# A change to a kernel

A Trainium2 kernel in raw Bass. Each change is traced through the code before it is run; then its result is given, and at the end why.

## The inputs

From the reference program:

~~~python
kernel_name = 'mk_vit_tower_d2_tok_img512_r4_e273f9'
~~~

The reference program's inputs, by name, type and shape:

~~~text
x: float32 [128, 2, 104, 104]
L0_tok_gamma: float32 [10, 104, 104]
L0_tok_beta: float32 [10, 104, 104]
L0_tok_W: float32 [128, 10, 8, 8]
L0_tok_b: float32 [128]
L0_attn_positions: float32 [256, 128]
L0_attn_scales: float32 [256]
L0_attn_values: float32 [256, 128]
L0_attn_W_out: float32 [128, 128]
L0_attn_b_out: float32 [128]
L0_ffn_weight: float32 [128, 128]
L1_ffn_router_w: float32 [64, 128]
L1_ffn_bias: float32 [64]
L1_ffn_shared_w_gate: float32 [2, 64, 128]
L1_ffn_shared_w_up: float32 [2, 64, 128]
L1_ffn_shared_w_down: float32 [2, 128, 64]
L1_ffn_w_gate: float32 [64, 64, 128]
L1_ffn_w_up: float32 [64, 64, 128]
L1_ffn_w_down: float32 [64, 128, 64]
~~~

## The kernel

This version passes the check below. Parts that the changes do not touch are left out, as marked.

~~~python
from contextlib import ExitStack
import concourse.bass as bass
from concourse import mybir
ALU = mybir.AluOpType
ACT = mybir.ActivationFunctionType
AX = mybir.AxisListType
F32 = mybir.dt.float32
BF16 = mybir.dt.bfloat16
I32 = mybir.dt.int32
U32 = mybir.dt.uint32
RMAX = bass.bass_isa.ReduceOp.max
B, CH, S, PATCH, HP = 128, 2, 104, 8, 4
NI = S // PATCH
T = NI * NI
D = 128
# ... lines 16 to 18 left out
TG = 4
# ... lines 20 to 51 left out
def after(eng, sem, value):
    if not isinstance(value, int) or value > 0:
        eng.wait_ge(sem, value)
# ... lines 55 to 96 left out
    def do(i, u):
        third, m = (u - late) % 3, (u - late) // 3
        c = 2 * m + (third == 2)
        for kind, lag, fn in parts:
            if kind == 'b':
                g = period * i + (u - lag)
                if not isinstance(g, int) or 0 <= g < nb:
                    fn(g, (u - lag) % 2, 3 * i + (u - lag) // 2)
            elif third != 1:
                g = 4 * i + (c - lag)
                if not isinstance(g, int) or r_first <= g < r_stop:
                    fn(g, (c - lag) % 4, i + (c - lag) // 4)
    longest = max([lag for kind, lag, fn in parts if kind == 'r'])
    stretch(eng, begin, end, place_of(max(r_first + longest, 4 + longest), late), min(nb, place_of(r_stop, late)),
            period, do)
def halves(fn):
    return lambda g, slot, rnd: fn(g, slot % 2, 2 * rnd + slot // 2)
def tiles_of(g, total=T):
    return min(TG, total - TG * g) if isinstance(g, int) else TG
def build(nc, io):
    def dram(name, shape):
        return nc.dram_tensor(name, shape, F32, kind="Internal").ap()
    h1d = dram("h1d", (B, T, D))
    h3d = dram("h3d", (N, D))
    h4d = dram("h4d", (N, D))
    ytk = dram("ytk", (128 * (NY + SPILL_Y), D))
    gbd = nc.dram_tensor("gbd", (18, T * D), BF16, kind="Internal").ap()
    xed = dram("xed", (ZR + 128 * (1 + SPILL_X), XW))
    out = io["out"].rearrange("b t d -> (b t) d")
    with ExitStack() as ctx:
        def sb(name, shape, dt=F32, c=ctx):
            return c.enter_context(nc.sbuf_tensor(name, shape, dt))
        def sem(name):
            return ctx.enter_context(nc.semaphore(name))
        bank = [ctx.enter_context(nc.psum_tensor(f"bank{i}", [128, 512], F32)) for i in range(4)]
        wide = [ctx.enter_context(nc.psum_tensor(f"wide{i}", [128, 1024], F32)) for i in range(2)]
        ident = sb("ident", [128, 128])
        identb = sb("identb", [128, 128], BF16)
        ones = sb("ones", [128, 128])
        onesb = sb("onesb", [128, 128], BF16)
        before = sb("before", [128, 128])
        beforeb = sb("beforeb", [128, 128], BF16)
        eps_ln = sb("eps_ln", [128, 1])
        tenth = sb("tenth", [128, 1])
        wq = sb("wq", [128, 128], BF16)
        fscale = sb("fscale", [128, 4])
        mur = sb("mur", [128, B, 2, 2])
        front(nc, io, sb, bank, wide, dict(
            ident=ident, identb=identb, ones=ones, onesb=onesb, before=before, beforeb=beforeb,
            eps_ln=eps_ln, tenth=tenth, wq=wq, fscale=fscale, mur=mur), h1d, gbd, ytk)
        back(nc, io, sb, sem, bank, wide, dict(
            ident=ident, identb=identb, ones=ones, onesb=onesb, before=before, beforeb=beforeb,
            wq=wq, fscale=fscale, mur=mur, eps_ln=eps_ln), h1d, h3d, h4d, xed, ytk, out)
def front(nc, io, sb0, bank, wide, c, h1d, gbd, ytk):
    used = []
    def sem(name):
        used.append(nc.alloc_semaphore(name=name))
        return used[-1]
    with ExitStack() as ctx:
        def sb(name, shape, dt=F32):
            return sb0(name, shape, dt, ctx)
        ident, ones, onesb = c["ident"], c["ones"], c["onesb"]
        H = sb("H", [128, T * D])
        img = H[:, 0:CH * S * S].rearrange("p (c r w) -> p c r w", c=CH, r=S)
        tok = H[:, :].rearrange("p (t d) -> p t d", d=D)
        w5 = sb("w5", [128, NCTX, D])
        gam = sb("gam", [128, T, NCTX])
        bet = sb("bet", [128, T, NCTX])
        tokb = sb("tokb", [1, D])
        post = sb("post", [128, NN])
        possq = sb("possq", [128, NN])
        psqr = sb("psqr", [1, NN])
        psq_parts = sb("psq_parts", [1, 3, NN], BF16)
        psq3 = sb("psq3", [3, NN], BF16)
        valt = sb("valt", [128, NN])
        wot = sb("wot", [128, D])
        bout = sb("bout", [1, D])
        v2 = sb("v2", [128, 2, D])
        scb = sb("scb", [128, NN])
        wffn = sb("wffn", [128, D])
# ... lines 177 to 182 stand in the diff
        mstdT = sb("mstdT", [18, 128], BF16)
        eps_tok = sb("eps_tok", [128, 1])
        tiny = sb("tiny", [128, 1])
        gbs = sb("gbs", [128, 2, 2, D])
        gparts = sb("gparts", [128, 2, 6, D], BF16)
        xs = sb("xs", [128, 2, TG, NCTX, 128])
        weff = sb("weff", [128, 2, TG, NCTX, 128])
        gbx = sb("gbx", [18, 2, TG * D], BF16)
        bst = sb("bst", [128, TG, 6])
        mv = sb("mv", [128, 2, TG, 2])
        std = sb("std", [128, 2, TG])
        rs0 = sb("rs0", [128, 2, TG])
        vr = sb("vr", [128, TG])
        xsq = sb("xsq", [128, 2, TG])
        xh = sb("xh", [128, 2, TG, D])
        xT = sb("xT", [128, TG, D])
        big = sb("big", [128, 6 * TG * NN])
        d2, lnr, rr = (big[:, i * TG * NN:(i + 1) * TG * NN].rearrange("p (j n) -> p j n", j=TG) for i in range(3))
        lg = big[:, 3 * TG * NN:5 * TG * NN].rearrange("p (s j n) -> p s j n", s=2, j=TG)
        mn = sb("mn", [128, 2, TG])
        zz = sb("zz", [128, 2, TG])
        rz = sb("rz", [128, TG])
        eT = big[:, 5 * TG * NN:6 * TG * NN].rearrange("p (j d) -> p j d", d=128)
        bst1 = sb("bst1", [128, TG, 6])
        mvs = sb("mvs", [128, TG, 2])
        mv1 = sb("mv1", [128, T, 2])
        hmax = sb("hmax", [128, T])
        hmin = sb("hmin", [128, T])
        hstd = sb("hstd", [128, T])
        am = sb("am", [128, 8])
        am2 = sb("am2", [128, 2])
        qtmp = sb("qtmp", [128, D])
        qm = sb("qm", [128, D])
        zeros = sb("zeros", [128, 384])
        ytz = ytk[0:128 * NY, :].rearrange("(p n) d -> p (n d)", p=128)
        s_img = [sem(f"s_img{i}") for i in range(4)]
        s_zero = sem("s_zero")
        yt_zero = sem("yt_zero")
        s_w = sem("s_w")
        s_first = sem("s_first")
        s_gpart = sem("s_gpart")
        s_pq = sem("s_pq")
        s_const = sem("s_const")
        s_fix = sem("s_fix")
        s_vc = sem("s_vc")
        s_sq = sem("s_sq")
        s_sh = sem("s_sh")
        s_var = sem("s_var")
        s_mstd = sem("s_mstd")
        s_mT = sem("s_mT")
        s_gb = sem("s_gb")
        s_gbs = sem("s_gbs")
        s_gbo = sem("s_gbo")
        s_psq = sem("s_psq")
# ... lines 237 to 242 stand in the diff
                sp.dma_start(H[:, i * w:(i + 1) * w], io["ximg"][:, i * w:(i + 1) * w]).then_inc(s_img[i], 16)
            image(0)
            for dst, src in ((w5, "w5"), (gam, "gam"), (bet, "bet")):
                sp.dma_start(dst[:, :, :], io[src]).then_inc(s_first, 16)
            sp.dma_start(tokb[:, :], io["tokb"]).then_inc(s_first, 16)
            for i in range(1, 4):
                image(i)
            for dst, src in ((post, "post"), (valt, "valt"), (wot, "wot"), (bout, "bout"), (wffn, "wffn")):
                sp.dma_start(dst[:, :], io[src]).then_inc(s_w, 16)
            sp.dma_start(scb[:, :], io["scales"].partition_broadcast(128)).then_inc(s_w, 16)
        def store_rows(sp):
            sp.wait_ge(s_gpart, 5)
            for i in range(3):
                rows = gbd[6 * i:6 * i + 6, :].rearrange("r (p d) -> p r d", d=D)
                for half, (p0, m) in enumerate(((0, 128), (128, T - 128))):
                    sp.dma_start(rows[p0:p0 + m], gparts[0:m, half, :, :]).then_inc(s_gbo, 16)
            sp.wait_ge(s_gbo, 96)
        def store_squares(sp):
            sp.wait_ge(s_psp, 5)
            for k in range(3):
                sp.dma_start(psq3[k:k + 1, :], psq_parts[:, k, :]).then_inc(s_ps3, 16)
        def constants(g):
            g.memset(c["ident"][:, :], 0.0).then_inc(s_const, 1)
            g.memset(c["before"][:, :], 0.0).then_inc(s_const, 1)
            g.memset(c["ones"][:, :], 1.0).then_inc(s_const, 1)
            g.memset(c["onesb"][:, :], 1.0).then_inc(s_const, 1)
            g.memset(c["eps_ln"][:, :], LN_EPS).then_inc(s_const, 1)
            g.memset(c["tenth"][:, :], 0.1).then_inc(s_const, 1)
            g.memset(eps_tok[:, :], TOK_EPS).then_inc(s_const, 1)
            g.memset(tiny[:, :], TINY).then_inc(s_const, 1)
            g.memset(gbs[:, :, :, :], 0.0).then_inc(s_const, 1)
            g.memset(zeros[:, :], 0.0).then_inc(s_zero, 1)
            g.memset(c["mur"][:, :, :, :], 0.0).then_inc(s_zero, 1)
            g.wait_ge(s_const, 9)
            g.affine_select(out=ident[:, :], in_=ident[:, :], compare_op=ALU.not_equal, fill=1.0, base=0,
                            pattern=[[-1, 128]], channel_multiplier=1).then_inc(s_fix, 1)
            g.affine_select(out=c["before"][:, :], in_=c["before"][:, :], compare_op=ALU.is_ge, fill=1.0,
                            base=0, pattern=[[-1, 128]], channel_multiplier=1).then_inc(s_fix, 1)
            g.wait_ge(s_fix, 2)
            g.tensor_copy(c["identb"][:, :], ident[:, :]).then_inc(s_fix, 1)
            g.tensor_copy(c["beforeb"][:, :], c["before"][:, :]).then_inc(s_fix, 1)
            g.wait_ge(s_fix, 4)
        def split_rows(g):
            g.wait_ge(s_gbs, 2)
            for k in range(3):
                part_k = gparts[:, :, 2 * k:2 * k + 2, :]
                g.tensor_copy(part_k, gbs[:, :, :, :]).then_inc(s_gpart, 1)
                if k < 2:
                    g.wait_ge(s_gpart, 2 * k + 1)
                    g.tensor_tensor(gbs[:, :, :, :], gbs[:, :, :, :], part_k, ALU.subtract).then_inc(s_gpart, 1)
                    g.wait_ge(s_gpart, 2 * k + 2)
        def split_squares(g):
            g.wait_ge(s_pq, 1)
            for k in range(3):
                g.tensor_copy(psq_parts[:, k, :], psqr[:, :]).then_inc(s_psp, 1)
                if k < 2:
                    g.wait_ge(s_psp, 2 * k + 1)
                    g.tensor_tensor(psqr[:, :], psqr[:, :], psq_parts[:, k, :], ALU.subtract).then_inc(s_psp, 1)
                    g.wait_ge(s_psp, 2 * k + 2)
        EDGES = [img[:, :, :, w0:w0 + HP] for w0 in (0, S - HP)] + [img[:, :, r0:r0 + HP, :] for r0 in (0, S - HP)]
        CORNERS = [img[:, :, r0:r0 + HP, w0:w0 + HP] for w0 in (0, S - HP) for r0 in (0, S - HP)]
        def weigh(v, link, base, dst):
            link(v.tensor_reduce(part[:, 30:31], part[:, base:base + 4], AX.X, ALU.add))
            link(v.tensor_reduce(part[:, 31:32], part[:, base + 4:base + 8], AX.X, ALU.add))
            link(v.tensor_reduce(part[:, 32:33], part[:, base + 8:base + 12], AX.X, ALU.add))
            link(v.scalar_tensor_tensor(part[:, 33:34], part[:, 30:31], 5.0, part[:, 32:33], ALU.mult, ALU.add))
            link(v.scalar_tensor_tensor(dst, part[:, 31:32], -2.0, part[:, 33:34], ALU.mult, ALU.add))
        def statistics(v):
            count = [0]
            def link(ins):
                count[0] += 1
                ins.then_inc(s_vc, 1)
                v.wait_ge(s_vc, count[0])
            w = CH * S * S // 4
            for i in range(4):
                v.wait_ge(s_img[i], 16)
                link(v.tensor_reduce(part[:, i:i + 1], H[:, i * w:(i + 1) * w], AX.X, ALU.add))
                if i == 0:
                    v.tensor_scalar(part[:, 60:61], part[:, 0:1], -1.0 / w, None, ALU.mult).then_inc(s_sh, 1)
                    v.wait_ge(s_sh, 1)
# ... lines 323 to 336 left out
            v.reciprocal(rstd[:, :], mstd[:, 1:2]).then_inc(s_mstd, 1)
# ... lines 338 to 346 left out
        def squares(a):
# ... lines 348 to 351 left out
            for i in range(4):
# ... lines 353 to 359 left out
                a.activation(big[:, 0:w], H[:, i * w:(i + 1) * w], ACT.Square, bias=part[:, 60:61],
                             accum_out=part[:, 16 + i:17 + i]).then_inc(s_sq, 1)
                a.wait_ge(s_sq, i + 1)
            for i, view in enumerate(EDGES + CORNERS):
                _, rows, cols = view.shape[1:]
                a.activation(big[:, 0:CH * rows * cols].rearrange("p (c r w) -> p c r w", c=CH, r=rows), view, ACT.Square,
                             bias=part[:, 60:61], accum_out=part[:, 20 + i:21 + i]).then_inc(s_sq, 1)
                a.wait_ge(s_sq, 5 + i)
            a.wait_ge(s_w, 96)
            a.activation(possq[:, :], post[:, :], ACT.Square).then_inc(s_psq, 1)
            a.wait_ge(s_psq, 1)
            a.activation(post[:, :], post[:, :], ACT.Copy, scale=-2.0).then_inc(s_psq, 1)
# ... lines 372 to 374 left out
            a.activation(mstd[:, 1:2], part[:, 44:45], ACT.Sqrt, bias=eps_tok[:, :]).then_inc(s_mstd, 1)
# ... lines 376 to 406 left out
        conv_done = sem("conv_done")
        h0_ready = sem("h0_ready")
        bn0 = sem("bn0")
        mv0 = sem("mv0")
        std0 = sem("std0")
        rs0_ready = sem("rs0_ready")
        vr_ready = sem("vr_ready")
        xsq_ready = sem("xsq_ready")
        xh_ready = sem("xh_ready")
# ... lines 416 to 430 left out
        out_done = sem("out_done")
        rz_ready = sem("rz_ready")
        h1_ready = sem("h1_ready")
        bn1 = sem("bn1")
        mvs_ready = sem("mvs_ready")
        mv1_ready = sem("mv1_ready")
        s_end = sem("s_end")
        s_std1 = sem("s_std1")
        s_am = sem("s_am")
        s_amall = sem("s_amall")
        s_rs1 = sem("s_rs1")
        s_mrT = sem("s_mrT")
        s_mur = sem("s_mur")
        psY = [bank[0], bank[1]]
        psT, psO = bank[2], bank[3]
        psD, psE = wide
        with nc.Block() as block:
            @block.sync
            def _(sp):
                begin_sp(sp)
                def load_x(g, slot, rnd):
                    nj = tiles_of(g)
                    after(sp, conv_done, g - 1)
                    sp.dma_start(xs[:, slot, 0:nj, :, :], io["xcol"][:, bass.ds(TG * g, nj), :, :])\
                        .then_inc(xs_in[slot], 16)
                def load_gb(g, slot, rnd):
                    nj = tiles_of(g)
                    sp.dma_start(gbx[:, slot, 0:nj * D], gbd[:, bass.ds(TG * D * g, nj * D)])\
                        .then_inc(gb_in[slot], 16)
                def clear(g, slot, rnd):
                    nj = tiles_of(g)
                    sp.dma_start(ytz[:, bass.ds(TG * TOPK * D * g, nj * TOPK * D)].rearrange("p (j n) -> p j n", n=384),
                                 zeros[:, :].unsqueeze(1).to_broadcast([128, 2 * nj, 384])).then_inc(yt_zero, 16)
                def store(g, slot, rnd):
                    nj = tiles_of(g)
                    sp.wait_ge(h1_ready, g + 1)
                    sp.dma_start(h1d[:, bass.ds(TG * g, nj), :], tok[:, bass.ds(TG * g, nj), :])\
                        .then_inc(h1_out[slot], 16)
                for g in range(2):
                    load_x(g, g, 0)
                store_rows(sp)
                for g in range(2):
                    load_gb(g, g, 0)
                store_squares(sp)
                sp.wait_ge(s_zero, 2)
                pipeline(sp, 0, GA, [(0, load_x), (0, load_gb), (2, clear), (7, store)], begin=2)
                sp.wait_ge(yt_zero, 16 * GA)
                sp.wait_ge(h1_out[0], 16 * (-(-GA // 2)))
                sp.wait_ge(h1_out[1], 16 * (GA // 2))
            @block.gpsimd
            def _(p):
                constants(p)
                p.wait_ge(s_first, 64)
                def fold(g, slot, rnd):
                    nj = tiles_of(g)
                    after(p, conv_done, g - 1)
                    for j in range(nj):
                        for k0, k1 in ((0, 3), (3, NCTX)):
                            ins = p.tensor_tensor(
                                weff[:, slot, j, k0:k1, :], w5[:, k0:k1, :],
                                gam[:, bass.ds(TG * g + j, 1), k0:k1].rearrange("p o c -> p (o c)").unsqueeze(2)
                                .to_broadcast([128, k1 - k0, 128]), ALU.mult)
                    ins.then_inc(weff_ready, 1)
                def scale(g, slot, rnd):
                    nj = tiles_of(g)
                    p.wait_ge(r_ready, g + 1)
                    after(p, lg_ready, g)
                    p.tensor_tensor(lnr[:, 0:nj, :], rr[:, 0:nj, :],
                                    scb[:, :].unsqueeze(1).to_broadcast([128, nj, NN]), ALU.mult).then_inc(rs_ready, 1)
                fold(0, 0, 0)
                split_rows(p)
                split_squares(p)
                fold(1, 1, 0)
                p.wait_ge(s_w, 96)
                pipeline(p, 0, GA, [(0, fold), (3, scale)], begin=2)
                p.wait_ge(s_am, 1)
                p.partition_all_reduce(am[:, 0:2], am2[:, :], 128, RMAX).then_inc(s_amall, 1)
            @block.tensor
            def _(pe):
                def conv_x(g, slot, rnd):
# ... lines 511 to 516 stand in the diff
                                      start=(j == 0 and k == 0), stop=False)
                def conv_gb(g, slot, rnd):
                    nj = tiles_of(g)
                    pe.wait_ge(gb_in[slot], 16 * (rnd + 1))
                    pe.matmul(psY[slot][:, 0:nj * D], mstdT[:, :], gbx[:, slot, 0:nj * D], start=False, stop=True)\
                        .then_inc(conv_done, 1)
                def turn(g, slot, rnd):
                    pe.wait_ge(xh_ready, g + 1)
                    after(pe, xT_ready, g)
                    for j in range(tiles_of(g)):
                        last = pe.transpose(psT[:, j * 128:(j + 1) * 128], xh[:, slot, j, :], ident[:, :])
                    last.then_inc(xt_done, 1)
                def cross(g, slot, rnd):
                    pe.wait_ge(xT_ready, g + 1)
                    after(pe, d2_ready, g)
                    pe.wait_ge(s_ps3, 48)
                    nj = tiles_of(g)
                    for j in range(0, nj, 2):
                        m = min(2, nj - j)
                        for i in range(j, j + m):
                            pe.matmul(psD[:, i * NN:(i + 1) * NN], xT[:, i, :], post[:, :], start=(i == j), stop=False)
                        last = pe.matmul(psD[:, j * NN:(j + m) * NN], onesb[0:3, :],
                                         psq3[:, :].unsqueeze(1).to_broadcast([3, m, NN]), start=False, stop=True)
                    last.then_inc(cross_done, 1)
                def turn_probs(g, slot, rnd):
                    pe.wait_ge(ex_ready, g + 1)
                    after(pe, eT_ready, g)
                    for j in range(tiles_of(g)):
                        for a in range(2):
                            last = pe.transpose(psE[:, (2 * j + a) * 128:(2 * j + a + 1) * 128],
                                                lg[:, slot, j, a * 128:(a + 1) * 128], ident[:, :])
                    last.then_inc(et_done, 1)
                def mix(g, slot, rnd):
                    pe.wait_ge(eT_ready, g + 1)
                    after(pe, h1_ready, g)
                    for j in range(tiles_of(g)):
                        for a in range(2):
                            last = pe.matmul(psO[:, j * D:(j + 1) * D], eT[:, 2 * j + a, :], v2[:, a, :],
                                             start=(a == 0), stop=(a == 1))
                    last.then_inc(out_done, 1)
                row_terms(pe)
                mixed_values(pe)
                position_squares(pe)
                conv_x(0, 0, 0)
                turn_moments(pe)
                pe.wait_ge(s_mT, 2)
                conv_gb(0, 0, 0)
                conv_x(1, 1, 0)
                conv_gb(1, 1, 0)
                turn(0, 0, 0)
                pipeline(pe, 0, GA, [(2, cross), (4, turn_probs), (0, conv_x), (0, conv_gb), (1, turn), (4, mix)], begin=2)
                pe.wait_ge(xT_ready, GA)
                pe.wait_ge(s_rs1, 1)
                for half, (t0, m) in enumerate(zip((0, HALF[0]), HALF)):
                    pe.transpose(psT[0:m, half * 128:(half + 1) * 128], hmin[:, t0:t0 + m], ident[:, :])
                    last = pe.transpose(psT[0:m, (2 + half) * 128:(3 + half) * 128], mv1[:, t0:t0 + m, 0], ident[:, :])
                last.then_inc(s_mrT, 1)
            @block.scalar
            def _(a):
                def copy_h0(g, slot, rnd):
                    a.wait_ge(conv_done, g + 1)
                    nj = tiles_of(g)
                    a.activation(tok[:, bass.ds(TG * g, nj), :], psY[slot][:, 0:nj * D].rearrange("p (j d) -> p j d", d=D),
                                 ACT.Copy, scale=rstd[:, 0:1]).then_inc(h0_ready, 1)
# ... lines 581 to 591 stand in the diff
                    nj = tiles_of(g)
                    a.activation(xT[:, 0:nj, :].rearrange("p j d -> p (j d)"), psT[:, 0:nj * D], ACT.Copy).then_inc(xT_ready, 1)
                def distance(g, slot, rnd):
                    nj = tiles_of(g)
                    a.wait_ge(xsq_ready, g + 1)
                    a.wait_ge(cross_done, g + 1)
                    after(a, lg_ready, g)
                    for j in range(nj):
                        last = a.activation(d2[:, j, :], psD[:, j * NN:(j + 1) * NN], ACT.Relu, bias=xsq[:, slot, j:j + 1])
                    last.then_inc(d2_ready, 1)
                    a.wait_ge(d2_ready, g + 1)
                    a.activation(lnr[:, 0:nj, :], d2[:, 0:nj, :], ACT.Ln, bias=tiny[:, :]).then_inc(lnd_ready, 1)
                    a.wait_ge(lnd_ready, g + 1)
                    a.activation(d2[:, 0:nj, :], lnr[:, 0:nj, :], ACT.Exp, scale=0.5).then_inc(dist_ready, 1)
                def inverse(g, slot, rnd):
                    nj = tiles_of(g)
                    a.wait_ge(dist_ready, g + 1)
                    after(a, lg_ready, g)
                    a.activation(lnr[:, 0:nj, :], d2[:, 0:nj, :], ACT.Ln, bias=c["tenth"][:, :]).then_inc(ln_ready, 1)
                    a.wait_ge(ln_ready, g + 1)
                    a.activation(rr[:, 0:nj, :], lnr[:, 0:nj, :], ACT.Exp, scale=-1.0).then_inc(r_ready, 1)
                def probs(g, slot, rnd):
                    a.wait_ge(mn_ready, g + 1)
                    after(a, rz_ready, g - 1)
                    for j in range(tiles_of(g)):
                        last = a.activation(lg[:, slot, j, :], lg[:, slot, j, :], ACT.Exp, scale=-1.0,
                                            bias=mn[:, slot, j:j + 1], accum_out=zz[:, slot, j:j + 1])
                    last.then_inc(ex_ready, 1)
                def copy_eT(g, slot, rnd):
                    nj = tiles_of(g)
                    a.wait_ge(et_done, g + 1)
                    after(a, out_done, g)
                    a.activation(eT[:, 0:2 * nj, :].rearrange("p j d -> p (j d)"), psE[:, 0:nj * 256], ACT.Copy)\
                        .then_inc(eT_ready, 1)
                squares(a)
                a.wait_ge(s_psq, 3)
                a.activation(psqr[:, :], wide[1][0:1, 0:NN], ACT.Copy).then_inc(s_pq, 1)
# ... lines 629 to 634 stand in the diff
                a.activation(hstd[:, :], mv1[:, :, 1], ACT.Sqrt, bias=c["eps_ln"][:, :]).then_inc(s_std1, 1)
            @block.vector
            def _(v):
                def stats(src, dst6, dst2, nj, done6, done2, g):
                    for j in range(nj):
                        last = v.bn_stats(dst6[:, j, :], src(j))
                    last.then_inc(done6, 1)
                    v.wait_ge(done6, g + 1)
                    v.nop(nofuse=True)
                    for j in range(nj):
# ... lines 645 to 659 stand in the diff
                                           ALU.mult, ALU.mult).then_inc(vr_ready, 1)
                    v.wait_ge(vr_ready, g + 1)
                    v.tensor_tensor(xsq[:, slot, 0:nj], vr[:, 0:nj], rs0[:, slot, 0:nj], ALU.mult).then_inc(xsq_ready, 1)
                def correct(g, slot, rnd):
                    nj = tiles_of(g)
                    v.wait_ge(r_ready, g + 1)
                    v.scalar_tensor_tensor(d2[:, 0:nj, :], d2[:, 0:nj, :], 0.1, rr[:, 0:nj, :], ALU.add, ALU.mult)\
                        .then_inc(t_ready, 1)
                def logits(g, slot, rnd):
                    nj = tiles_of(g)
                    v.wait_ge(t_ready, g + 1)
                    v.wait_ge(rs_ready, g + 1)
                    after(v, et_done, g - 1)
                    v.scalar_tensor_tensor(lg[:, slot, 0:nj, :], d2[:, 0:nj, :], 2.0, lnr[:, 0:nj, :],
                                           ALU.subtract, ALU.mult).then_inc(lg_ready, 1)
                    v.wait_ge(lg_ready, g + 1)
                    v.tensor_reduce(mn[:, slot, 0:nj], lg[:, slot, 0:nj, :], AX.X, ALU.min).then_inc(mn_ready, 1)
                def residual(g, slot, rnd):
                    nj = tiles_of(g)
                    v.wait_ge(ex_ready, g + 1)
# ... lines 680 to 685 stand in the diff
                    last.then_inc(h1_ready, 1)
                def stats1(g, slot, rnd):
                    nj = tiles_of(g)
                    v.wait_ge(h1_ready, g + 1)
                    here = tok[:, bass.ds(TG * g, nj), :]
                    v.tensor_reduce(hmax[:, bass.ds(TG * g, nj)], here, AX.X, ALU.max)
                    v.tensor_reduce(hmin[:, bass.ds(TG * g, nj)], here, AX.X, ALU.min)
                    stats(lambda j: tok[:, bass.ds(TG * g + j, 1), :].rearrange("p o d -> p (o d)"), bst1,
                          lambda j: mvs[:, j, :], nj, bn1, mvs_ready, g)
                    v.wait_ge(mvs_ready, g + 1)
                    v.tensor_reduce(mv1[:, bass.ds(TG * g, nj), :], mvs[:, 0:nj, :].unsqueeze(3), AX.X, ALU.max)\
                        .then_inc(mv1_ready, 1)
                statistics(v)
                pipeline(v, 0, GA, [(3, correct), (1, stats0), (3, logits), (1, normalise0), (5, residual),
                                    (5, stats1)])
                count = [0]
                s_vf = s_end
                def link(ins):
                    count[0] += 1
                    ins.then_inc(s_vf, 1)
                    v.wait_ge(s_vf, count[0])
                v.wait_ge(mv1_ready, GA)
                link(v.tensor_tensor(hmax[:, :], hmax[:, :], mv1[:, :, 0], ALU.subtract))
                link(v.tensor_tensor(hmin[:, :], mv1[:, :, 0], hmin[:, :], ALU.subtract))
                link(v.tensor_tensor(hmax[:, :], hmax[:, :], hmin[:, :], ALU.max))
                v.wait_ge(s_std1, 1)
                link(v.reciprocal(hmin[:, :], hstd[:, :]))
                v.nop(nofuse=True).then_inc(s_rs1, 1)
                link(v.tensor_tensor(hmax[:, :], hmax[:, :], hmin[:, :], ALU.mult))
                link(v.tensor_reduce(am2[:, 0:1], hmax[:, :], AX.X, ALU.max))
                link(v.tensor_reduce(am[:, 2:3], wffn[:, :], AX.X, ALU.max))
                link(v.tensor_reduce(am[:, 3:4], wffn[:, :], AX.X, ALU.min))
                link(v.tensor_scalar(am[:, 3:4], am[:, 3:4], -1.0, None, ALU.mult))
                v.tensor_tensor(am2[:, 1:2], am[:, 2:3], am[:, 3:4], ALU.max).then_inc(s_am, 1)
                v.wait_ge(s_amall, 1)
                link(v.tensor_scalar(am[:, 0:2], am[:, 0:2], 1e-12, None, ALU.max))
                link(v.reciprocal(am[:, 4:6], am[:, 0:2]))
                link(v.tensor_scalar(am[:, 6:8], am[:, 4:6], FP8_MAX, None, ALU.mult))
                link(v.tensor_copy(c["fscale"][:, 0:1], am[:, 6:7]))
                link(v.tensor_tensor(am[:, 2:3], am[:, 0:1], am[:, 1:2], ALU.mult))
                link(v.tensor_scalar(c["fscale"][:, 1:2], am[:, 2:3], 1.0 / FP8_MAX / FP8_MAX, None, ALU.mult))
                quantise(v, link, wffn[:, :], am[:, 7:8], qtmp[:, :], qm[:, :], c["wq"][:, :])
                v.wait_ge(s_mrT, 1)
                v.wait_ge(s_zero, 2)
                mur = c["mur"]
                for half, m in enumerate(HALF):
                    link(v.tensor_scalar(mur[0:m, :, half, 0], psT[0:m, half * 128:(half + 1) * 128],
                                         c["fscale"][0:m, 0:1], None, ALU.mult))
                for half, m in enumerate(HALF):
                    v.scalar_tensor_tensor(mur[0:m, :, half, 1], psT[0:m, (2 + half) * 128:(3 + half) * 128], -1.0,
                                           mur[0:m, :, half, 0], ALU.mult, ALU.mult).then_inc(s_mur, 1)
                v.wait_ge(s_mur, 2)
    nc.clear_and_free_semaphores(used)
    nc.all_engine_barrier()
def quantise(v, link, src, scale, tmp, mag, dst):
    link(v.tensor_scalar(tmp, src, scale, FP8_MAX, ALU.mult, ALU.min))
    link(v.tensor_scalar(mag.bitcast(I32), tmp.bitcast(I32), 0x7F800000, None, ALU.bitwise_and))
    link(v.tensor_scalar(mag, mag, MINEXP, ROUND, ALU.max, ALU.mult))
    link(v.scalar_tensor_tensor(tmp, tmp, -FP8_MAX, mag, ALU.max, ALU.add))
    link(v.tensor_tensor(dst, tmp, mag, ALU.subtract))
def back(nc, io, sb0, sem, bank, wide, c, h1d, h3d, h4d, xed, ytk, out):
    ident, identb, ones, onesb = c["ident"], c["identb"], c["ones"], c["onesb"]
    before, beforeb, wq, fscale, mur = c["before"], c["beforeb"], c["wq"], c["fscale"], c["mur"]
    NB = B // 2
    GR = GA
    ES = 4
    EI = 8
    C1 = GSTEPS[0][1]
    early = ExitStack()
    def sb(name, shape, dt=F32):
        return sb0(name, shape, dt)
    def sb_early(name, shape, dt=F32):
        return sb0(name, shape, dt, early)
    def entries(engine, table, first, count, top):
        return nc.values_load_multi_w_load_instructions(
            table[0:1, bass.ds(first, count)], engines=[engine], min_val=0, max_val=top,
            skip_runtime_bounds_check_because="the chip computes the table and keeps it within the bounds")[1]
    wgu = sb("wgu", [128, NE, 2 * F])
    wdt = sb("wdt", [F, NE, D])
    rwt = sb("rwt", [128, NE])
# ... lines 766 to 845 left out
    the = sb("the", [128, 2, TG, F])
# ... lines 847 to 894 left out
    with nc.Block() as block:
        @block.gpsimd
        def _(p):
# ... lines 898 to 910 left out
            def scatter(g, slot, rnd):
# ... lines 912 to 916 left out
                for j in range(nj):
                    for k in range(TOPK):
                        p.indirect_dma_start(
                            xed[:, :], bass.IndirectOffsetOnAxis(ap=idxs[:, slot, j, k:k + 1], axis=0),
                            xr[:, slot, j, :], None).then_inc(scat[slot], 16)
            def spread(q, slot, rnd):
# ... lines 923 to 925 left out
                for j in range(TG):
                    p.indirect_dma_start(
                        ytk[:, :], bass.IndirectOffsetOnAxis(ap=idxy[:, slot, j:j + 1], axis=0),
# ... lines 929 to 933 left out
        def _(sp):
            def load_h1(g, slot, rnd):
                after(sp, n["h2_r"], g - 1)
                src = h1d[bass.ds(2 * g, 2), :, :].rearrange("b t d -> t b d")
                sp.dma_start(h1s[:, slot, 0:4:2, :], src[0:HALF[0]]).then_inc(h1_in[slot], 16)
                sp.dma_start(h1s[0:HALF[1], slot, 1:4:2, :], src[HALF[0]:T]).then_inc(h1_in[slot], 16)
            def store_h3(g, slot, rnd):
                sp.wait_ge(n["h3_r"], g + 1)
                dst = h3d[bass.ds(2 * T * g, 2 * T), :].rearrange("(b t) d -> t b d", t=T)
# ... lines 943 to 945 left out
            def load_h3(g, slot, rnd):
# ... lines 947 to 952 left out
                sp.dma_start(h3s[:, slot, 0:nj, :],
                             h3d[bass.ds(TG * 128 * g, nj * 128), :].rearrange("(p j) d -> p j d", p=128))\
                    .then_inc(h3_in[slot], 16)
            def store_h4(g, slot, rnd):
                nj = tiles_of(g)
                sp.wait_ge(n["h4_r"], g + 1)
                sp.dma_start(h4d[bass.ds(TG * 128 * g, nj * 128), :].rearrange("(p j) d -> p j d", p=128),
                             h4[:, slot, 0:nj, :]).then_inc(h4_out[slot], 16)
            def load_weights(g, slot, rnd):
                sp.dma_start(wgu[:, bass.ds(g, 1), :], io["wgu"][:, bass.ds(g, 1), :]).then_inc(n["s_wt"], 16)
                sp.dma_start(wdt[:, bass.ds(g, 1), :], io["wdt"][:, bass.ds(g, 1), :]).then_inc(n["s_wt"], 16)
# ... lines 964 to 972 left out
            def load_rows(q, slot, rnd):
# ... lines 974 to 976 left out
                for j, row in enumerate(rows):
                    sp.dma_start(xin[:, slot, j, :], xed[bass.ds(row, 128), :]).then_inc(xin_in[slot], 16)
            def load_y(g, slot, rnd, kept=False):
                nj = tiles_of(g)
                after(sp, n["ot_r"], g - 1)
                sp.dma_start(yg[:, slot, 0:nj, :, :],
                             ytk[0:128 * NY, :].rearrange("(p t k) d -> p t k d", p=128, k=TOPK)[:, bass.ds(TG * g, nj), :, :])\
# ... lines 984 to 986 left out
                sp.dma_start(h4s[:, slot, 0:nj, :],
                             h4d[bass.ds(TG * 128 * g, nj * 128), :].rearrange("(p j) d -> p j d", p=128))\
                    .then_inc(h4_in[slot], 16)
            def store_out(g, slot, rnd):
                nj = tiles_of(g)
                sp.wait_ge(n["ot_r"], g + 1)
                sp.dma_start(out[bass.ds(TG * 128 * g, nj * 128), :].rearrange("(p j) d -> p j d", p=128),
# ... lines 994 to 1005 left out
            def zero_tail(q, slot, rnd):
                row, = entries(SP, ttail, q - 2 * ES, 1, ZR - 128)
                sp.dma_start(xed[bass.ds(row, 128), :], zrow[:, :]).then_inc(n["tail_z"], 16)
# ... lines 1009 to 1030 left out
        def _(pe):
# ... lines 1032 to 1117 left out
            def up(q, slot, rnd):
# ... lines 1119 to 1122 left out
                for j, e in enumerate(experts):
                    last = pe.matmul(eG[slot % 2][:, j * 128:(j + 1) * 128], xeT[:, slot % 2, j, :],
                                     wgu[:, bass.ds(e, 1), :].rearrange("p o f -> p (o f)"), start=True, stop=True)
# ... lines 1126 to 1133 left out
            def down(q, slot, rnd):
# ... lines 1135 to 1138 left out
                for j, e in enumerate(experts):
                    last = pe.matmul(eO[slot % 2][:, j * D:(j + 1) * D], hT[:, slot % 2, j, :],
                                     wdt[:, bass.ds(e, 1), :].rearrange("p o f -> p (o f)"), start=True, stop=True)
# ... lines 1142 to 1179 left out
        def _(a):
# ... lines 1181 to 1191 left out
            def expo(g, slot, rnd):
# ... lines 1193 to 1195 left out
                for h, (e, ps, m) in enumerate(((e0, pS0, HALF[0]), (e1, pS1, HALF[1]))):
                    for i in range(2):
                        last = a.activation(e[0:m, i, 0:T], ps[0:m, T * i:T * i + T], ACT.Exp, scale=SCALE,
                                            accum_out=zsum[0:m, slot, 2 * i + h:2 * i + h + 1])
                    last.then_inc(n["e_r"], 1)
            def norm_q(g, slot, rnd):
                a.wait_ge(h1_in[slot], 32 * (rnd + 1))
                a.activation(mrs[:, slot, :], mur[:, bass.ds(2 * g, 2), :, :].rearrange("p i h m -> p (i h m)"), ACT.Copy)\
# ... lines 1204 to 1206 left out
                for j in range(4):
                    last = a.activation(xq[:, j, :], h1s[:, slot, j, :], ACT.Identity, scale=mrs[:, slot, 2 * j:2 * j + 1],
                                        bias=mrs[:, slot, 2 * j + 1:2 * j + 2])
                last.then_inc(n["xq_r"], 1)
            def root_x(g, slot, rnd):
                a.wait_ge(n["mvc_r"], g + 1)
                after(a, n["rb_r"], g)
                a.activation(sdb[:, :], mvc[:, :, 1], ACT.Sqrt, bias=c["eps_ln"][:, :]).then_inc(n["sdb_r"], 1)
            def root_r(g, slot, rnd):
# ... lines 1216 to 1218 left out
                a.activation(sdc[:, 0:nj], mvd[:, 0:nj, 1], ACT.Sqrt, bias=c["eps_ln"][:, :]).then_inc(n["sdc_r"], 1)
# ... lines 1220 to 1225 left out
            def tanh(g, slot, rnd):
# ... lines 1227 to 1229 left out
                a.activation(th[:, 0:nj, :], rC[:, 0:nj * 128].rearrange("p (j f) -> p j f", j=nj),
                             ACT.Tanh, scale=0.5).then_inc(n["th_r"], 1)
            def probs(g, slot, rnd):
                a.wait_ge(n["nl_r"], g + 1)
                after(a, n["den_r"], g)
                for j in range(tiles_of(g)):
                    last = a.activation(ex[:, j, :], lo[:, j, 0:NE], ACT.Exp, bias=top1[:, slot % 2, j:j + 1],
# ... lines 1237 to 1240 left out
                a.activation(e6[:, 0:tiles_of(g), :], d6[:, 0:tiles_of(g), :], ACT.Exp).then_inc(n["e6_r"], 1)
# ... lines 1242 to 1246 left out
            def tanh_e(q, slot, rnd):
                a.wait_ge(n["geu_done"], q + 1)
                after(a, n["ae_r"], q - 1)
                a.activation(the[:, slot % 2, :, :], eG[slot % 2][:, :].rearrange("p (j f) -> p j f", j=TG)[:, :, 0:F],
                             ACT.Tanh, scale=0.5).then_inc(n["the_r"], 1)
            def copy_y(q, slot, rnd):
# ... lines 1253 to 1256 left out
                for j in range(TG):
                    last = a.activation(yo[:, slot % ES, j, :], eO[slot % 2][:, j * D:(j + 1) * D], ACT.Copy,
                                        scale=gi[:, slot, j, 0:1])
# ... lines 1260 to 1264 left out
        def _(v):
            def stats(src, dst6, dst2, nj, done6, done2, g):
                for j in range(nj):
                    last = v.bn_stats(dst6[:, j, :], src[:, j, :])
                last.then_inc(n[done6], 1)
                v.wait_ge(n[done6], g + 1)
                v.nop(nofuse=True)
                for j in range(nj):
                    last = v.bn_aggr(dst2[:, j, :], dst6[:, j, :])
                last.then_inc(n[done2], 1)
                v.wait_ge(n[done2], g + 1)
# ... lines 1276 to 1292 left out
            def ffn_out(g, slot, rnd):
# ... lines 1294 to 1299 left out
                stats(h2[:, slot, :, :], bstc, mvc, 4, "bnc", "mvc_r", g)
# ... lines 1301 to 1320 left out
            def stats_r(g, slot, rnd):
                v.wait_ge(h3_in[slot], 16 * (rnd + 1))
                after(v, n["x4_r"], g)
                stats(h3s[:, slot, :, :], bstd, mvd, tiles_of(g), "bnd", "mvd_r", g)
# ... lines 1325 to 1526 left out
            def pick(q, slot, rnd):
                v.wait_ge(xin_in[slot % ES], 64 * (2 * rnd + slot // ES + 1))
                after(v, n["found_r"], q)
                v.tensor_tensor(match[:, :, :], xini[:, slot % ES, :, XI + 2:XG],
                                texpb[:, bass.ds(TG * q, TG)].unsqueeze(2).to_broadcast([128, TG, TOPK]), ALU.is_equal)\
# ... lines 1532 to 1647 left out
~~~

## The check

Each version is built for the chip and then run in the instruction-level simulator with its race detector on. The run must end, and the outputs must be finite and agree with the reference within bounds. A version can fail by a data race, a semaphore race, a deadlock, NaN or inf, wrong values, a read of memory that it has not written, or a refusal by the build. The simulator fills memory that was never written with NaN and refuses most reads of bytes that still belong to an earlier tile. The race detector takes semaphore waits and drains, with what follows from them, as order. Queue order serves between TensorE's matmuls and transposes, except in the row-tile case below; on another engine it does not order a compute instruction's write after an earlier compute instruction's read, whatever the distance. It also counts as data races, when nothing orders them, two engines on one PSUM bank and 32-partition quadrant, reads included; two matmuls from different row tiles of one tiling mode into one bank and quadrant; and two Pool instructions in which different Q7 cores both read or both write the same 16 partitions, the cores being counted from each operand's start partition. A wait on an engine's compute instruction covers its earlier compute instructions. Most reads of SBUF or PSUM bytes last written under another tensor's name are refused, padding included.

## Change 1, to the kernel above

~~~diff
--- before.py
+++ after.py
@@ -177,6 +177,7 @@
         part = sb("part", [128, 64])
         mstd = sb("mstd", [128, 2])
         rstd = sb("rstd", [128, 1])
+        rstdf = sb("rstdf", [128, 2])
         mparts = sb("mparts", [128, 3, 2], BF16)
         mrest = sb("mrest", [128, 2])
         mpairs = sb("mpairs", [128, 3, 3, 2])
@@ -237,6 +238,7 @@
         s_psp = sem("s_psp")
         s_ps3 = sem("s_ps3")
         s_v2 = sem("s_v2")
+        s_rstdf = sem("s_rstdf")
         def begin_sp(sp):
             w = CH * S * S // 4
             def image(i):
@@ -511,6 +513,7 @@
                     pe.wait_ge(xs_in[slot], 16 * (rnd + 1))
                     pe.wait_ge(weff_ready, g + 1)
                     after(pe, h0_ready, g - 1)
+                    after(pe, xh_ready, g - 1)
                     for j in range(tiles_of(g)):
                         for k in range(NCTX):
                             pe.matmul(psY[slot][:, j * D:(j + 1) * D], xs[:, slot, j, k, :], weff[:, slot, j, k, :],
@@ -581,11 +584,12 @@
                 def inverse_std(g, slot, rnd):
                     a.wait_ge(mv0, g + 1)
                     nj = tiles_of(g)
-                    a.activation(std[:, slot, 0:nj], mv[:, slot, 0:nj, 1], ACT.Ln, bias=c["eps_ln"][:, :])\
-                        .then_inc(std0, 1)
+                    a.activation(std[:, slot, 0:nj], mv[:, slot, 0:nj, 1], ACT.Ln, scale=rstdf[:, 0:1],
+                                 bias=c["eps_ln"][:, :]).then_inc(std0, 1)
                     a.wait_ge(std0, g + 1)
                     after(a, xsq_ready, g - 1)
-                    a.activation(rs0[:, slot, 0:nj], std[:, slot, 0:nj], ACT.Exp, scale=-0.5).then_inc(rs0_ready, 1)
+                    a.activation(rs0[:, slot, 0:nj], std[:, slot, 0:nj], ACT.Exp, scale=-0.5, bias=rstdf[:, 1:2])\
+                        .then_inc(rs0_ready, 1)
                 def copy_xT(g, slot, rnd):
                     a.wait_ge(xt_done, g + 1)
                     after(a, cross_done, g)
@@ -629,6 +633,9 @@
                 a.wait_ge(s_mstd, 3)
                 a.nop(nofuse=True)
                 a.preload_act_table_set("natural_log_exp_and_others")
+                a.activation(rstdf[:, 0:1], rstd[:, :], ACT.Square).then_inc(s_rstdf, 1)
+                a.activation(rstdf[:, 1:2], rstd[:, :], ACT.Ln).then_inc(s_rstdf, 1)
+                a.wait_ge(s_rstdf, 2)
                 pipeline(a, 0, GA, [(2, distance), (4, copy_eT), (2, inverse), (0, copy_h0), (1, copy_xT), (3, probs),
                                     (0, inverse_std)])
                 a.wait_ge(mv1_ready, GA)
@@ -645,15 +652,15 @@
                         last = v.bn_aggr(dst2(j), dst6[:, j, :])
                     last.then_inc(done2, 1)
                 def stats0(g, slot, rnd):
-                    v.wait_ge(h0_ready, g + 1)
-                    stats(lambda j: tok[:, bass.ds(TG * g + j, 1), :].rearrange("p o d -> p (o d)"), bst,
+                    v.wait_ge(conv_done, g + 1)
+                    stats(lambda j: psY[slot][:, j * D:(j + 1) * D], bst,
                           lambda j: mv[:, slot, j, :], tiles_of(g), bn0, mv0, g)
                 def normalise0(g, slot, rnd):
                     nj = tiles_of(g)
                     after(v, xt_done, g - 1)
                     v.wait_ge(rs0_ready, g + 1)
                     for j in range(nj):
-                        last = v.tensor_scalar(xh[:, slot, j, :], tok[:, bass.ds(TG * g + j, 1), :].rearrange("p o d -> p (o d)"),
+                        last = v.tensor_scalar(xh[:, slot, j, :], psY[slot][:, j * D:(j + 1) * D],
                                                mv[:, slot, j, 0:1], rs0[:, slot, j:j + 1], ALU.subtract, ALU.mult)
                     last.then_inc(xh_ready, 1)
                     v.scalar_tensor_tensor(vr[:, 0:nj], mv[:, slot, 0:nj, 1], float(D), rs0[:, slot, 0:nj],
@@ -680,6 +687,7 @@
                     v.reciprocal(rz[:, 0:nj], zz[:, slot, 0:nj]).then_inc(rz_ready, 1)
                     v.wait_ge(rz_ready, g + 1)
                     v.wait_ge(out_done, g + 1)
+                    v.wait_ge(h0_ready, g + 1)
                     for j in range(nj):
                         t = tok[:, bass.ds(TG * g + j, 1), :].rearrange("p o d -> p (o d)")
                         last = v.scalar_tensor_tensor(t, psO[:, j * D:(j + 1) * D], rz[:, j:j + 1], t, ALU.mult, ALU.add)
~~~

### Trace

1. Hunks in order.
 - A new SBUF tile `rstdf` [128, 2] in F32 (8 bytes a partition).
 - A new semaphore `s_rstdf`.
 - `conv_x` gains `after(pe, xh_ready, g - 1)` before writing `psY[slot]`.
 - `inverse_std` gives its Ln `scale=rstdf[:, 0:1]` and its Exp `bias=rstdf[:, 1:2]`.
 - The ACT prologue gains a Square and a Ln into `rstdf`, and a wait for 2.
 - `stats0` waits on `conv_done` instead of `h0_ready` and reads `psY[slot]` (bank 0 or 1) instead of `tok`.
 - `normalise0` reads `psY[slot]` instead of `tok`.
 - `residual` gains `v.wait_ge(h0_ready, g + 1)`.

2. `rstdf`: who writes it before the first read? Column 0 gets Square(rstd) and column 1 gets Ln(rstd), both on ACT. Their input is written on VectorE by `v.reciprocal(rstd[:, :], mstd[:, 1:2]).then_inc(s_mstd, 1)`, and ACT passes `a.wait_ge(s_mstd, 3)` just before. The final increment site in print is that reciprocal, although lines 338 to 346 are left out. `copy_h0` already relied on the same wait for `scale=rstd[:, 0:1]`. Both writes increment `s_rstdf`, and ACT waits for 2 before entering the pipeline, so every later `inverse_std` sees landed values. The semaphore is only ever incremented by ACT and is in `used`, hence cleared at the end. These accesses are ordered.

3. Legality of the operands. Scale and bias as [128, 1] pointer operands are what the Trainium skill's ScalarE page describes. In `normalise0`, VectorE takes one PSUM tensor, `psY[slot][:, j * D:(j + 1) * D]`, with two pointer scalars in SBUF of one dtype, F32. The PSUM limit of one tensor input is kept. `bn_stats` takes one PSUM input of 128 elements. Nothing here is out of bounds: nj = 4 gives columns 0 to 511, one 2 KiB bank.

4. Are the values the same? Let y be the bank's content and r = rstd. Before, h0 = r·y, and the statistic was var(h0) = r²·var(y). Now mv holds the mean and variance of y. Ln gives ln(r²·var(y) + eps). Exp gives exp(−0.5·that + ln r) = r / sqrt(r²·var(y) + eps). Then xh = (y − mean(y))·rs0, which equals (h0 − mean(h0)) / sqrt(var(h0) + eps). The lines for `vr` and `xsq` give D·var(y)·rs0·rs0 = D·r²·var(y) / (r²·var(y) + eps), as before. The arithmetic agrees, with r positive because it is the reciprocal of a square root.

5. Is the bank overwritten too early? `conv_x(2)` reuses bank 0. It waits for `h0_ready` ≥ 1 (the copy of group 0) and now `xh_ready` ≥ 1, whose increment rides the last `tensor_scalar` of `normalise0(0)`. `stats0(0)` comes earlier on VectorE and its results feed that operation through `mv0`, ACT and `rs0_ready`. For g = 20, bank 0 waits for xh_ready ≥ 19, meaning groups 0 to 18; the last user, 18, is covered. PE's writes against both readers are closed by the two `after` lines.

6. Does that added wait form a cycle? `conv_x(2)` needs xh(0). xh(0) needs `rs0_ready` 1, which needs `mv0` 1, which needs `stats0(0)`, which needs `conv_done` 1, issued by PE before the pipeline. ACT's `copy_h0(0)` also needs only `conv_done` 1. In steady state `conv_x(g)` needs xh(g − 2), whose producers need conv(g − 2). VectorE's `residual(g − 5)` needs h0 of an older group. No cycle appears.

7. Now the two readers of one bank. ACT runs
`a.wait_ge(conv_done, g + 1)` then `a.activation(tok[...], psY[slot][:, 0:nj * D]..., ACT.Copy, scale=rstd[:, 0:1]).then_inc(h0_ready, 1)`.
VectorE runs
`v.wait_ge(conv_done, g + 1)` then `v.bn_stats(dst6[:, j, :], src(j))` with src `psY[slot][:, j * D:(j + 1) * D]`.
Formerly VectorE waited for `h0_ready` and read SBUF, so of the two only ACT touched the bank. Question: does anything now order `copy_h0(g)` against `stats0(g)`?

8. First trip, g = 0, bank 0. VectorE comes from `statistics(v)`; ACT from its prologue of table preload, Square and Ln. Both wait for conv_done ≥ 1. VectorE's path to `stats0(0)` contains no wait on `h0_ready`, because the only remaining ones are in `residual`, whose lag of 5 puts it behind. ACT's `copy_h0(0)` does not wait on `bn0` or `mv0`; `inverse_std(0)` does, but it stands after `copy_h0(0)` in the part list `(0, copy_h0), ..., (0, inverse_std)`. So no order either way.

9. Middle trip, g = 20, bank 0. VectorE reaches `stats0(20)` after `normalise0(19)`, which waited on rs0_ready ≥ 20, so ACT has passed `inverse_std(19)` and with it `copy_h0(19)`. ACT reaches `copy_h0(20)` having waited on mv0 ≥ 20, that is `stats0(19)`. Group 20 is one step past each of these on both sides. VectorE's other waits there (`correct`, `logits`) concern older groups. The single event conv_done = 21 releases both engines onto bank 0, all four quadrants. The tail group behaves the same on its own bank.

10. Does `normalise0(g)` share the fault? It waits on rs0_ready ≥ g + 1, which follows `copy_h0(g)` on ACT, and a wait on an engine's compute instruction covers its earlier compute instructions. So that read is closed; only the `bn_stats` reads stay open.

11. Is a read against a read harmless? The Trainium skill's page "PSUM — Partial Sum Buffer" says that ScalarE and VectorE accessing one bank and quadrant at once collide, reads against reads included, and that software must guard by bank and quadrant. The check's detector counts exactly this as a data race.

12. The new wait in `residual`: tok is written by ACT and read on VectorE there; `v.wait_ge(h0_ready, g + 1)` closes it, replacing what `stats0` lost.

13. Weighing: arithmetic, buffer reuse, new names and waits hold. The one open place is `copy_h0(g)` and `stats0(g)` reading `psY[slot]`, unordered for every group, present already at group 0 and independent of schedule. The forecast is a reported PSUM bank conflict between ScalarE and VectorE, ahead of any value comparison.

Verdict before the run: it fails with a data race (chance of passing: 4 in 100).

### Result

The version failed with a data race.

~~~text
PsumBankConflict: PSUM bank conflict (core 0): Activation READ(bank0) and the earlier DVE READ(bank0) both use PSUM bank 0, partitions 0-31, and nothing orders them: the earlier instruction is DVE instruction #41 and engine Activation is only synchronized with DVE instructions through #37.
Prior Instruction I-1551 : DVE BNStats out=[dt.float32@bst_set+18:[[24, 128], [1, 6]]] in=[dt.float32@bank0_set+384:[[512, 128], [1, 128]]]  update:S[bn0]++1
Current Instruction I-1127 : ACT Activation wait:S[conv_done]>=1 out=[dt.float32@H_set:[[21632, 128], [1, 512]]] in=[dt.float32@bank0_set:[[512, 128], [1, 512]], 0, dt.float32@rstd_set:[[1, 128], [1, 1]], 0] func=ActivationFunctionType.Copy  update:S[h0_ready]++1
~~~

## Trying a fix

Steps 7 and 8 found it: Activation's `copy_h0(0)` reads bank 0 unordered with DVE #41, the offset-384 BNStats of `stats0(0)`; Activation knows DVE only through #37. Making `copy_h0` wait on `bn0` orders them while statistics still start from `conv_done`.

~~~diff
--- before.py
+++ after.py
@@ -579,4 +579,5 @@
                 def copy_h0(g, slot, rnd):
                     a.wait_ge(conv_done, g + 1)
+                    a.wait_ge(bn0, g + 1)
                     nj = tiles_of(g)
                     a.activation(tok[:, bass.ds(TG * g, nj), :], psY[slot][:, 0:nj * D].rearrange("p (j d) -> p j d", d=D),
~~~

`bn0` rides the group's last `bn_stats`, so its count covers all reads of that bank; `normalise0` still follows the copy through `rs0_ready`. The new risk is a cycle, but `stats0(g)` needs only `inverse(g - 2)`, earlier in the same ACT step, and older groups. ACT already waited for `mv0` later in that step. What remains is a value error or a second conflict hidden by the first; both look unlikely. Chance of passing: 90 in 100.

The patched version passed the check.

The pass confirms that the `bn0` wait orders the pair and adds no cycle; the patched version was not run on a chip. The patch cures the fault and gives up the overlap of copy and statistics within a group, which one bank forbids. "covers all reads of that bank" holds only for `bn_stats`: `normalise0` reads it too, behind `rs0_ready`. "needs only `inverse(g - 2)`" leaves out the group's own `conv_done`.

## Why change 1 failed

The rule that decides the case is printed in the check and on the Trainium skill's PSUM page: two engines that use one bank and 32-partition quadrant with nothing to order them conflict, reads included. Before the change `stats0` waited on `h0_ready` and read `tok` in SBUF, so of `copy_h0` and `stats0` only `copy_h0`, on ScalarE, read the bank. On a chip, overlapping reads raise `PSUM_COLLISION` and mostly return wrong data, as that page measured; this version was not run on one.

The trace in hindsight. Steps 7, 8 and 11 decide the case and hold: the missing order was asked about, found absent at group 0, and judged by the read-against-read rule. The recounts hold too: for g = 20 the added wait is 19, covering group 18, and nj = 4 spans 512 columns.

Step 10's claim fits the patched version, where `normalise0` still reads the bank behind `rs0_ready`. It also makes step 12's wait in `residual` redundant: VectorE has passed `rs0_ready` for that group in `normalise0`, and that follows `copy_h0` on ScalarE. So that wait replaces nothing that was missing.

The pass bears out steps 4 and 5 on the rescaled arithmetic and the bank reuse. Step 2 rested partly on left-out lines around the `s_mstd` increments; the pass supports it.

To carry over. When a read moves from an SBUF copy to the PSUM bank it was copied from, check that the new reader, if it runs on another engine than the copy, is ordered against the copying engine's read, and not only against the matmul that wrote the bank.
